# A change to a kernel

A Trainium2 kernel in raw Bass. Each change is traced through the code before it is run; then its result is given, and at the end why.

## The inputs

From the reference program:

~~~python
kernel_name = 'mk_early_fusion_embed_d1_tok_img768_r4_3b362c'
~~~

The reference program's inputs, by name, type and shape:

~~~text
x: float32 [8, 3, 128, 128]
x_txt: int32 [8, 128]
itok_BS_0_4999: int32 [8, 128]
mask_BS_i0_1: int32 [8, 128]
pos_BS: int32 [8, 128]
L0_tok_patch_w: float32 [192, 3, 16, 16]
L0_tok_patch_b: float32 [192]
L0_tok_ln_g: float32 [192]
L0_tok_ln_b: float32 [192]
L0_tok_qkv_w: float32 [192, 576]
L0_tok_qkv_b: float32 [576]
L0_tok_proj_w: float32 [192, 192]
L0_tok_proj_b: float32 [192]
L0_tok_ff1_w: float32 [192, 768]
L0_tok_ff1_b: float32 [768]
L0_tok_ff2_w: float32 [768, 192]
L0_tok_ff2_b: float32 [192]
L0_txt_word_table: float32 [30522, 192]
L0_txt_domain_table: float32 [1250, 128]
L0_txt_pos_table: float32 [128, 192]
L0_txt_type_table: float32 [2, 192]
L0_txt_proj_w: float32 [192, 128]
L0_txt_proj_b: float32 [192]
L0_txt_ln_gamma: float32 [192]
L0_txt_ln_beta: float32 [192]
L0_attn_ln1_g: float32 [192]
L0_attn_ln1_b: float32 [192]
L0_attn_attn_qkv_w: float32 [192, 576]
L0_attn_attn_qkv_b: float32 [576]
L0_attn_attn_proj_w: float32 [192, 192]
L0_attn_attn_proj_b: float32 [192]
L0_attn_ssm_qkv_w: float32 [192, 576]
L0_attn_ssm_qkv_b: float32 [576]
L0_attn_ssm_out_w: float32 [192, 192]
L0_attn_ssm_out_b: float32 [192]
L0_attn_ssm_ln_g: float32 [192]
L0_attn_ssm_ln_b: float32 [192]
L0_attn_out_w: float32 [192, 192]
L0_attn_out_b: float32 [192]
L0_attn_mlp_w1: float32 [192, 768]
L0_attn_mlp_b1: float32 [768]
L0_attn_mlp_w2: float32 [768, 192]
L0_attn_mlp_b2: float32 [192]
L0_attn_lnm_g: float32 [192]
L0_attn_lnm_b: float32 [192]
L0_ffn_gate_w: float32 [16, 192]
L0_ffn_shared_wg: float32 [2, 192, 768]
L0_ffn_shared_wu: float32 [2, 192, 768]
L0_ffn_shared_wd: float32 [2, 768, 192]
L0_ffn_wg: float32 [16, 192, 768]
L0_ffn_wu: float32 [16, 192, 768]
L0_ffn_wd: float32 [16, 768, 192]
~~~

## The kernel

This version passes the check below. Parts that the changes do not touch are left out, as marked.

~~~python
import numpy as np
import concourse.bass as bass
from concourse import mybir
from contextlib import ExitStack
F32 = mybir.dt.float32
I32 = mybir.dt.int32
U32 = mybir.dt.uint32
ALU = mybir.AluOpType
ACT = mybir.ActivationFunctionType
AX = mybir.AxisListType
B = 8
IMG = 64
TXT = 128
L = IMG + TXT
D = 192
KC = 2
DC = D // KC
FF = 768
FM = FF // 128
NH, DH = 12, 16
HG = NH // 4
NI = B * IMG
IT = NI // 128
PAIRS = B // 2
PT = 2 * L
TP = PT // 128
NT = PAIRS * TP
NTOK = B * L
QC = L // 2
E_R, E_S = 16, 2
NE = E_R + E_S
TOPK = 2
# ... lines 33 to 52 left out
def build(nc, a, out):
    ctx = ExitStack()
    with ctx:
        def sb(name, shape, dt=F32):
            return ctx.enter_context(nc.sbuf_tensor(name, shape, dt))
        def sem(name):
            return ctx.enter_context(nc.semaphore(name))
        ident = sb("ident", [128, 128])
        ones = sb("ones", [1, 512])
        cols = sb("cols", [128, NCOL])
# ... lines 63 to 69 stand in the diff
        w_sout = sb("w_sout", [128, HG, D])
        pick_sum = sb("pick_sum", [128, 128])
        tiny = sb("tiny", [1, 128])
        head_rows = sb("head_rows", [128, 4])
        w_out = sb("w_out", [DC, KC, D])
        w_m1 = sb("w_m1", [DC, KC, FF])
# ... lines 76 to 87 stand in the diff
        weight = sb("weight", [128, TOPK, NT])
        earlier = sb("earlier", [128, 128])
# ... lines 90 to 96 stand in the diff
        PS = ctx.enter_context(nc.psum_tensor("PS", [128, 8, 512], F32))
        ld_const = sem("ld_const")
# ... lines 99 to 104 left out
        gathered = [sem(f"gathered{b}") for b in range(B)]
        set_up = sem("set_up")
        vs = sem("dve_step")
        stored = sem("stored")
        names = """patch_mm a_ve a_rs a_z a_zT a_xg a_x a_ff1 a_h a_ff2 a_y a_mm a_q a_k a_vmm a_v a_s a_sub a_exp
# ... lines 110 to 118 stand in the diff
        S = {n: sem(n) for n in names}
        scr = ExitStack()
# ... lines 121 to 148 left out
        words = tb("words", [128, B, D])
# ... lines 150 to 154 left out
        mvT = tb("mvT", [128, B, 2])
        veT = tb("veT", [128, B])
        rsT = tb("rsT", [128, B])
        stT = tb("stT", [128, 6])
        scr.close()
        x3 = sb("x3", [128, NT, D])
# ... lines 161 to 163 left out
        def tb2(name, shape, dt=F32):
            return scr2.enter_context(nc.sbuf_tensor(name, shape, dt))
        hp = tb2("hp", [128, TP, D])
        xl = tb2("xl", [128, TP, D])
        z = tb2("z", [128, TP, D])
# ... lines 169 to 175 stand in the diff
        nm = tb2("nm", [QC, 2, 2])
        pb = tb2("pb", [QC, 2, 2, L])
        pts = tb2("pts", [QC, 2, 2 * L])
        lin = tb2("lin", [QC, 2, L + QC])
        aoT = tb2("aoT", [128, 2, HG, PT])
        slT = tb2("slT", [DC, KC, PT])
# ... lines 182 to 198 stand in the diff
        beyond = tb3("beyond", [128, E_R, NT])
        tiles_of = tb3("tiles_of", [128, E_R])
        ends = tb3("ends", [128, E_R])
        ones_e = tb3("ones_e", [128, E_R])
        base = tb3("base", [128, E_R])
        at_slot = tb3("at_slot", [128, NT, E_R])
        pick = tb3("pick", [128, NT, E_R])
# ... lines 206 to 243 left out
        def _(sp):
# ... lines 245 to 273 left out
            def load(i, n, j):
# ... lines 275 to 277 left out
                at = slice(i, i + 1) if static else bass.ds(i, 1)
# ... lines 279 to 283 left out
                sp.dma_start(xs[:, j:j + 1, :], x_tiles[at].rearrange("o p d -> p o d")).then_inc(S[f"r_x{j}"], 16)
            in_order(load)(sp, 2, 1)
            for s in range(3):
                sp.wait_ge(S["final"], 4 * (s + 1))
                for t in range(4 * s, 4 * s + 4):
                    p, t = divmod(t, TP)
                    if t == 0:
                        for k in range(2):
                            sp.dma_start(out[2 * p + k, 0:IMG, :], acc[IMG * k:IMG * k + IMG, TP * p, :]).then_inc(stored, 16)
                    else:
                        sp.dma_start(out[2 * p + t - 1, IMG:L, :], acc[:, TP * p + t, :]).then_inc(stored, 16)
            sp.wait_ge(stored, 16 * 2 * B)
# ... lines 296 to 308 stand in the diff
                for j, (dst, table) in enumerate(((words, "word_table"), (types, "type_table"), (poss, "pos_table"),
                                                  (dom, "domain_table"))):
                    pool.indirect_dma_start(dst[:, b, :], None, a[table],
                                            bass.IndirectOffsetOnAxis(ap=ids[:, j, b:b + 1].bitcast(U32), axis=0)
                                            ).then_inc(gathered[b], 16)
            for i in range(IT):
                pool.wait_ge(S["a_ve"], i + 1)
                pool.tensor_tensor(rs[:, i:i + 1], ve[:, i:i + 1], minus_half[:, 0:1], ALU.pow).then_inc(S["a_rs"], 1)
            for b in range(B):
                pool.wait_ge(gathered[b], 64)
                pool.tensor_tensor(types[:, b, :], types[:, b, :], poss[:, b, :], ALU.add).then_inc(S["t_tp"], 1)
            pool.wait_ge(ld_txt, 48)
            for b in range(B):
                pool.wait_ge(S["t_ve"], b + 1)
                pool.tensor_tensor(rsT[:, b:b + 1], veT[:, b:b + 1], minus_half[:, 0:1], ALU.pow).then_inc(S["t_rs"], 1)
                pool.wait_ge(S["t_z"], b + 1)
                pool.tensor_tensor(zT_[:, b % 2, :], zT_[:, b % 2, :], gam_txt[:, :], ALU.mult).then_inc(S["t_g"], 1)
                pool.wait_ge(S["t_g"], b + 1)
                pool.tensor_tensor(h_sb[:, IT + b, :], zT_[:, b % 2, :], bet_txt[:, :], ALU.add).then_inc(S["h_txt"], 1)
            pool.wait_ge(S["h_img"], IT)
            pool.wait_ge(S["h_txt"], B)
            pool.wait_ge(ld_attn, 13 * 16)
            pool.memset(va[:, :, :, :, DH:DH + 1], 1.0)
# ... lines 332 to 346 stand in the diff
                        pool.wait_ge(S["b_e"], it * (2 * HG) + (n + 1))
                        pool.tensor_tensor(carrier_p[:, :], minus_half[:, 0:1], minus_half[:, 1:2], ALU.add)
                        pool.tensor_scalar(ee[:, ty - 2, :], ee[:, ty - 2, :], 1.0, None, ALU.min).then_inc(S["b_clip"], 1)
                        pool.wait_ge(S["b_clip"], it * (2 * HG) + (n + 1))
                        pool.wait_ge(S["b_r"], it * (2 * HG) + (n + 1))
                        pool.tensor_tensor(qk[:, ty, g, :], qk[:, ty, g, :], ee[:, ty - 2, :], ALU.add).then_inc(S["b_phi"], 1)
                        n += 1
                pool.wait_ge(S["b_q"], it * HG + HG)
# ... lines 355 to 365 stand in the diff
                for u in range(2 * NH):
                    bb, h = divmod(u, NH)
                    if u >= 2:
                        pool.wait_ge(S["b_att"], it * (2 * NH) + (u - 1))
# ... lines 370 to 392 stand in the diff
                for k in range(TOPK):
                    pool.indirect_dma_start(x_slots, bass.IndirectOffsetOnAxis(ap=slot[:, k, t:t + 1].bitcast(U32), axis=0),
                                            x3[:, t, :], None).then_inc(S["scattered"], 16)
            def store(i, n, j):
                pool.wait_ge(S["r_ye"], i + 3)
                at = slice(i, i + 1) if isinstance(i, int) else bass.ds(i, 1)
                pool.dma_start(y_tiles[at].rearrange("o p d -> p o d"), ys[:, j:j + 1, :]).then_inc(S[f"r_st{j}"], 16)
# ... lines 400 to 408 left out
        def _(act):
# ... lines 410 to 414 left out
            def gelu_tanh(base):
                for m in range(FM):
                    bank = m % 4 if base == 0 else 2 + m % 4
# ... lines 418 to 429 left out
            for i in range(IT):
# ... lines 431 to 435 left out
                act.activation(ptA[:, :, :].rearrange("p h q -> p (h q)"),
                               PS[0:IMG, 4:7, :].rearrange("p a b -> p (a b)"), ACT.Copy).then_inc(S["a_ptc"], 1)
                act.wait_ge(S["a_oT"], i + 1)
                act.activation(aTA[:, :, 128 * i:128 * i + 128], PS[0:DC, 7, 256:512].rearrange("p (c t) -> p c t", c=KC),
                               ACT.Copy).then_inc(S["a_at"], 1)
            gelu_tanh(FM)
            for i in range(IT):
                act.wait_ge(S["a_hmm"], i + 1)
                act.activation(h_sb[:, i, :], PS[:, 6 + i % 2, 0:D], ACT.Copy).then_inc(S["h_img"], 1)
            for b in range(B):
                act.wait_ge(S["t_dT"], b + 1)
                if b >= 2:
                    act.wait_ge(S["t_pm"], b - 1)
# ... lines 449 to 455 stand in the diff
                    for lo, hi, src in ((0, IMG, PS[0:DC, c, 0:128]), (IMG, L, PS[0:DC, c, 128:PT])):
                        act.activation(seq[:, :, lo:hi], src.rearrange("p (b s) -> p b s", b=2), ACT.Identity,
                                       bias=col("ln1_b", c, DC), scale=col("ln1_g", c, DC)).then_inc(S["b_xn"], 1)
                for g in range(HG):
                    act.wait_ge(S["b_mm"], it * (4 * HG) + (4 * g + 2))
                    act.activation(qk[:, 1, g, :], PS[:, 1, 0:PT], ACT.Identity, bias=col("k_b", g)).then_inc(S["b_k"], 1)
                    for ty, bias in ((2, "q2_b"), (3, "k2_b")):
# ... lines 463 to 465 left out
                        act.activation(ee[:, ty - 2, :], PS[:, ty, 0:PT], ACT.Exp, bias=col(bias, g)).then_inc(S["b_e"], 1)
# ... lines 467 to 471 left out
                def weights_out(u):
                    act.wait_ge(S["b_pT"], it * (2 * NH) + (u + 1))
                    if u >= 2:
                        act.wait_ge(S["b_o"], it * (2 * NH) + (u - 1))
                    act.activation(pts[:, u % 2, :], PS[0:QC, 3, 0:2 * L], ACT.Copy).then_inc(S["b_ptc"], 1)
                def group_out(n):
                    act.wait_ge(S["b_o"], it * (2 * NH) + (4 * n + 4))
# ... lines 479 to 487 stand in the diff
                        act.wait_ge(S["b_pT"], it * (2 * NH) + (u - 1))
                    for q in range(2):
                        e = act.activation(pb[:, u % 2, q, :], sm[:, u % 2, q, :], ACT.Exp, bias=nm[:, u % 2, q:q + 1])
                    e.then_inc(S["b_ex"], 1)
                    if u >= 1:
# ... lines 493 to 503 stand in the diff
                        act.activation(dst[:, c, :], PS[0:DC, bank + c, 0:PT], ACT.Identity, bias=col(b_name, c, DC),
                                       scale=col(g_name, c, DC)).then_inc(S[done], 1)
                gain("c_sl", "c_z1T", slT, "ssm_ln_g", "ssm_ln_b", 4)
                gain("c_m", "c_z2T", mT, "lnm_g", "lnm_b", 4)
                for m in range(FM):
# ... lines 509 to 519 stand in the diff
                        n = e * 3 * FM + m
# ... lines 521 to 524 left out
            act.sem_inc(S["r_ye"], 2)
# ... lines 526 to 550 left out
        def _(dve):
# ... lines 552 to 554 left out
            def link(ins, alone=False):
                links[0] += 1
                ins.then_inc(vs, 1)
                dve.wait_ge(vs, links[1] + links[0])
# ... lines 559 to 572 stand in the diff
                                  ).then_inc(S["a_z"], 1)
            dve.wait_ge(ld_tok, 7 * 16)
            for c in range(KC):
                dve.wait_ge(S["a_xg"], c + 1)
                v = xT[:, c, :].rearrange("p (b s) -> p b s", s=IMG)
                dve.tensor_tensor(v, v, pe_tab[:, c:c + 1, :].broadcast_to([DC, B, IMG]), ALU.add).then_inc(S["a_x"], 1)
# ... lines 579 to 601 left out
            for c in range(KC):
                dve.wait_ge(S["a_pj"], c + 1)
                dve.scalar_tensor_tensor(y1T[:, c, :], PS[0:DC, c, :], col("tok_proj_b", c, DC), xT[:, c, :],
                                         ALU.add, ALU.add).then_inc(S["a_x1"], 1)
            for b in range(B):
                dve.wait_ge(S["t_pm"], b + 1)
# ... lines 608 to 614 stand in the diff
                dve.tensor_scalar(zT_[:, b % 2, :], words[:, b, :], mvT[:, b, 0:1], rsT[:, b:b + 1], ALU.subtract, ALU.mult
# ... lines 616 to 639 stand in the diff
                                      ).then_inc(S["b_q"], 1)
                    for ty in (2, 3):
                        dve.wait_ge(S["b_mm"], it * (4 * HG) + (4 * g + ty + 1))
# ... lines 643 to 648 stand in the diff
                        dve.wait_ge(S["b_ex"], it * (2 * NH) + (u - 1))
                    carry()
                    dve.copy_predicated(sm[:, u % 2, :, :].rearrange("p a b -> p (a b)"),
                                        keep[:, :, :].rearrange("p a b -> p (a b)"),
                                        PS[0:QC, u % 2, 0:2 * L]).then_inc(S["b_cp"], 1)
                    dve.wait_ge(S["b_cp"], it * (2 * NH) + (u + 1))
                    dve.reduce_max(nm[:, u % 2, :], sm[:, u % 2, :, :], AX.X, negate=True).then_inc(S["b_nm"], 1)
                    dve.wait_ge(S["b_att"], it * (2 * NH) + (u + 1))
                    if u >= 2:
# ... lines 658 to 709 stand in the diff
            link(dve.memset(before[:, 0, :], 0.0))
            dve.wait_ge(S["d_cnt"], 2)
            in_tile = PS[:, 5, 0:NT * E_R].rearrange("p (t e) -> p t e", e=E_R)
            for t in range(NT):
                dst = before[:, t + 1, :] if t + 1 < NT else count[:, :]
# ... lines 715 to 749 left out
            def routed_sum(s):
                dve.wait_ge(S[f"fetched{s}"], 16 * TOPK * 4)
                dve.wait_ge(S["e_acc"], 4 + NT + 4 * (s + 1))
                for t in range(4 * s, 4 * s + 4):
                    for k in range(TOPK):
                        ins = dve.scalar_tensor_tensor(acc[:, t, :], yg[k][:, t, :], weight[:, k, t:t + 1], acc[:, t, :],
# ... lines 756 to 770 left out
        def _(pe):
            def accumulate(dst, pairs):
                for k, (lhs, rhs) in enumerate(pairs):
                    mm = pe.matmul(dst, lhs, rhs, start=(k == 0), stop=(k == len(pairs) - 1))
                return mm
# ... lines 776 to 781 left out
            for i in range(IT):
                pe.wait_ge(S["a_z"], i + 1)
                for c in range(KC):
                    mm = pe.transpose(PS[0:DC, 4 + c, 128 * i:128 * i + 128], zA[:, i, DC * c:DC * c + DC], ident[:, :])
# ... lines 786 to 813 left out
            def img_scores(i):
                if i >= 1:
                    pe.wait_ge(S["a_sub"], i)
                for w in range(2):
                    at = 128 * i + IMG * w
                    for g in range(HG):
                        for r in range(4):
                            mm = pe.matmul(PS[IMG * w:IMG * w + IMG, r, IMG * g:IMG * g + IMG],
# ... lines 822 to 828 left out
            for i in range(IT):
# ... lines 830 to 834 left out
                for k in range(NH):
                    mm = pe.transpose(PS[0:IMG, 4 + k // 4, 128 * (k % 4):128 * (k % 4) + 128], pA[:, i % 2, k, :],
# ... lines 837 to 841 left out
                for w in range(2):
                    for k in range(NH):
                        h = 4 * (k % HG) + k // HG
                        mm = pe.matmul(PS[IMG * w:IMG * w + IMG, 7, (DH + 1) * h:(DH + 1) * (h + 1)],
# ... lines 846 to 848 left out
                for c in range(KC):
                    mm = pe.transpose(PS[0:DC, 7, 256 + 128 * c:384 + 128 * c],
# ... lines 851 to 859 left out
            for i in range(IT):
                if i >= 2:
                    pe.wait_ge(S["h_img"], i - 1)
                at = slice(128 * i, 128 * i + 128)
                dst = PS[:, 6 + i % 2, :]
# ... lines 865 to 867 left out
                for c in range(KC):
                    mm = pe.matmul(dst[:, DC * c:DC * c + DC], y1T[:, c, at], ident[0:DC, 0:DC], start=False, stop=(c == KC - 1))
                mm.then_inc(S["a_hmm"], 1)
            pe.wait_ge(ld_txt, 48)
            for b in range(B):
# ... lines 873 to 875 left out
                pe.transpose(PS[:, b % 2, 0:128], dom[:, b, :], ident[:, :]).then_inc(S["t_dT"], 1)
                pe.wait_ge(S["t_dc"], b + 1)
                if b >= 2:
                    pe.wait_ge(S["t_ve"], b - 1)
                accumulate(PS[:, 2 + b % 2, 0:D], [(domT[:, b % 2, :], w_txt[:, :]), (ones[:, 0:128], row("txt_proj_b"))]
                           ).then_inc(S["t_pm"], 1)
# ... lines 882 to 895 stand in the diff
                        if g >= 1:
# ... lines 897 to 916 left out
                def scores(u):
# ... lines 918 to 922 left out
                    for q in range(2):
                        mm = pe.matmul(PS[0:QC, u % 2, L * q:L * q + L], qx[:, u % 2, 0, QC * q:QC * q + QC],
# ... lines 925 to 928 left out
                    for k in range(2):
                        mm = pe.matmul(PS[0:QC, 2, L * k:L * k + L - QC * k], qk[:, 3, g, seq + QC * k:seq + QC * k + QC],
                                       qx[:, u % 2, 1, QC * k:L], start=True, stop=True)
                    mm.then_inc(S["b_att"], 1)
                def turn(u):
# ... lines 934 to 936 left out
                    for k in range(2):
                        for q in range(2):
                            mm = pe.transpose(PS[0:QC, 3, L * k + QC * q:L * k + QC * q + QC],
                                              pb[:, u % 2, q, QC * k:QC * k + QC], ident[0:QC, 0:QC])
                    mm.then_inc(S["b_pT"], 1)
                def values(u):
                    bb, h = divmod(u, NH)
                    r, g = h % 4, h // 4
                    pe.wait_ge(S["b_ptc"], it * (2 * NH) + (u + 1))
                    pe.wait_ge(S["b_lin"], it * (2 * NH) + (u + 1))
                    if bb == 1 and r == 0:
                        pe.wait_ge(S["b_oc"], it * (2 * HG) + (g + 1))
# ... lines 949 to 951 left out
                    for k in range(2):
                        mm = pe.matmul(o[:, L + QC * k:2 * L], va[:, 2 * bb + k, 1, h, :], lin[:, u % 2, L * k:L * k + L - QC * k],
                                       start=(k == 0), stop=(k == 1))
                    mm.then_inc(S["b_o"], 1)
# ... lines 956 to 962 stand in the diff
                for u in range(2 * NH):
# ... lines 964 to 972 left out
                tiles = [slice(128 * t, 128 * t + 128) for t in range(TP)]
                pe.wait_ge(S["b_ao"], it * (2 * HG) + 2 * HG)
                for t in range(TP):
                    accumulate(PS[:, t, 0:D], [(aoT[:, 1, g, tiles[t]], w_sout[:, g, :]) for g in range(HG)]
                               + [(ones[:, 0:128], row("ssm_out_b"))]).then_inc(S["c_so"], 1)
# ... lines 978 to 989 stand in the diff
                        pe.wait_ge(S["c_h"], it * FM + (m - 3))
                    accumulate(PS[:, m % 4, 0:PT], [(w_m1[:, c, 128 * m:128 * m + 128], mT[:, c, :]) for c in range(KC)]
                               ).then_inc(S["c_ff1"], 1)
                pe.wait_ge(S["c_h"], it * FM + FM)
# ... lines 994 to 1004 stand in the diff
                pe.matmul(PS[:, 4 + k, 0:NT * E_R], w[:, :], mask[:, :, :].rearrange("p t e -> p (t e)"), start=True, stop=True
                          ).then_inc(S["d_cnt"], 1)
            pe.wait_ge(S["d_slot"], 1)
            def shared(e):
                with pe.Fori(0, 3) as s:
                    x = x3T[:, :, bass.ds(s * 512, 512)]
                    for m in range(FM):
                        n = e * 3 * FM + m
                        pe.wait_ge(S["e_gu"], s * FM + (n + 1))
                        for k in range(2):
                            mm = accumulate(PS[:, 2 * k + m % 2, :],
# ... lines 1016 to 1025 left out
            def turn_tokens(n, j):
                pe.wait_ge(S[f"r_x{j}"], n * 16 + 16)
                for c in range(KC):
                    mm = pe.transpose(PS[0:DC, 6 + j, 128 * c:128 * c + 128], xs[:, j, DC * c:DC * c + DC], ident[:, :])
# ... lines 1030 to 1037 left out
            def up(i, n, j):
# ... lines 1039 to 1041 left out
                for k, (done, read) in enumerate((("r_g", "r_sg"), ("r_u", "r_h"))):
                    if not static or i >= 1:
                        pe.wait_ge(S[read], i)
                    for m in range(FM):
                        mm = accumulate(PS[:, 2 * k + m // 4, 128 * (m % 4):128 * (m % 4) + 128],
                                        [(w_rgu[:, j, k, c, 128 * m:128 * m + 128], xt[:, j, c, :]) for c in range(KC)])
                    mm.then_inc(S[done], 1)
                if not static or i + 1 < RT:
                    turn_tokens(n + j, 1 - j)
                if not static or i >= 1:
                    down(i - 1, n - 1 + j, 1 - j)
# ... lines 1053 to 1059 stand in the diff
        return np.ascontiguousarray(w.reshape(-1, p, w.shape[-1]).transpose(1, 0, 2))
    def spread(w):
        o = np.zeros(w.shape[:-1] + (NH, 32), f)
# ... lines 1063 to 1118 left out
    a["tile_no"] = np.arange(RT, dtype=f)[None]
    q, k = np.arange(L)[:, None], np.arange(L)[None]
    near = (k <= q) & (k > q - WINDOW)
# ... lines 1122 to 1128 stand in the diff
    a["pe_tab"] = chunks(np.ascontiguousarray(pe.T), DC)
    return a
# ... lines 1131 to 1141 left out
~~~

## The check

Each version is built for the chip and then run in the instruction-level simulator with its race detector on. The run must end, and the outputs must be finite and agree with the reference within bounds. A version can fail by a data race, a semaphore race, a deadlock, NaN or inf, wrong values, a read of memory that it has not written, or a refusal by the build. The simulator fills memory that was never written with NaN and refuses most reads of bytes that still belong to an earlier tile. The race detector takes semaphore waits and drains, with what follows from them, as order. Queue order serves between TensorE's matmuls and transposes, except in the row-tile case below; on another engine it does not order a compute instruction's write after an earlier compute instruction's read, whatever the distance. It also counts as data races, when nothing orders them, two engines on one PSUM bank and 32-partition quadrant, reads included; two matmuls from different row tiles of one tiling mode into one bank and quadrant; and two Pool instructions in which different Q7 cores both read or both write the same 16 partitions, the cores being counted from each operand's start partition. A wait on an engine's compute instruction covers its earlier compute instructions. Most reads of SBUF or PSUM bytes last written under another tensor's name are refused, padding included.

## Change 1, to the kernel above

~~~diff
--- before.py
+++ after.py
@@ -63,7 +63,7 @@
         rows = sb("rows", [1, NROW])
         keep = sb("keep", [QC, 2, L], I32)
         causal = sb("causal", [QC, L + QC])
-        rank = sb("rank", [128, TP, E_R])
+        rank = sb("rank", [128, NT, E_R])
         w_qk = sb("w_qk", [DC, 4, KC, HG * 128])
         w_v = sb("w_v", [DC, KC, 2 * D])
         w_aproj = sb("w_aproj", [128, HG, D])
@@ -76,12 +76,11 @@
         w_m2 = sb("w_m2", [128, FM, D])
         w_gate = sb("w_gate", [DC, KC, E_R])
         minus_half = sb("minus_half", [128, 4])
-        minus_one = sb("minus_one", [128, 1])
         phi_b = sb("phi_b", [128, 2 * HG])
         zeros = sb("zeros", [128, D])
         carrier = sb("carrier", [128, 1])
         carrier_p = sb("carrier_p", [128, 1])
-        h_sb = sb("h_sb", [128, IT + B, D])
+        h_sb = sb("h_sb", [128, IT + B + 2, D])
         acc = sb("acc", [128, NT, D])
         x3T = sb("x3T", [DC, KC, NTOK])
         chosen = sb("chosen", [128, TOPK, NT, E_R])
@@ -90,7 +89,7 @@
         ones_sq = sb("ones_sq", [128, 128])
         steps = sb("steps", [128, NT])
         tile_no = sb("tile_no", [1, RT])
-        st = sb("st", [128, 6])
+        st = sb("st", [128, TP, 6])
         mv = sb("mv", [128, 4, 2])
         ve = sb("ve", [128, 4])
         rs = sb("rs", [128, 4])
@@ -110,9 +109,9 @@
             a_pT a_ptc a_o a_on a_oT a_at a_pj a_x1 a_hmm h_img
             t_tp t_dT t_dc t_pm t_ve t_rs t_z t_g h_txt
             b_hp b_ve1 b_rs1 b_x b_ve2 b_rs2 b_z b_zT b_xn b_mm b_q b_k b_r b_e b_clip b_phi b_vmm b_v b_s b_att
-            b_cp b_nm b_ex b_pT b_ptc b_qx b_lin b_o b_oc b_dn b_dc b_rc b_ao
+            b_cp b_nm b_ex b_pT b_ptc b_qx b_lin b_o b_oc b_dn b_rc b_ao
             c_so c_ve1 c_rs1 c_z1 c_z1T c_sl c_pj c_u c_mm c_x2 c_ve2 c_rs2 c_z2 c_z2T c_m c_ff1 c_h c_ff2 c_hx c_h2
-            c_ve3 c_rs3 c_x3 c_x3T c_x3s c_lg c_ls c_ex c_cw pair_done
+            c_ve3 c_rs3 c_x3 c_x3T c_x3s c_lg c_ls c_ex c_cw c_x3c
             d_m d_cnt d_slot zeroed scattered
             e_up e_sg e_gu e_dn e_acc
             r_w0 r_w1 r_d0 r_d1 r_x0 r_x1 r_xT r_xe r_g r_sg r_u r_h r_y r_ye r_st0 r_st1 fetched0 fetched1 fetched2 final""".split()
@@ -169,7 +168,7 @@
         xnT = tb2("xnT", [DC, KC, PT])
         qk = tb2("qk", [128, 4, HG, PT])
         hT = tb2("hT", [128, FM, PT])
-        o_raw, o_sum, ee = hT[:, 0:2, :], hT[:, 2:4, :], hT[:, 4:6, :]
+        o_raw, o_rec, ee = hT[:, 0:2, :], hT[:, 2:4, :], hT[:, 4:6, :]
         va = tb2("va", [QC, 4, 2, NH, HS])
         qx = tb2("qx", [128, 2, 2, L])
         sm = tb2("sm", [QC, 2, 2, L])
@@ -182,17 +181,14 @@
         uT = slT
         x2 = tb2("x2", [128, TP, D])
         hx = tb2("hx", [128, TP, D])
-        h2 = tb2("h2", [128, TP, D])
+        zn = tb2("zn", [128, TP, D])
         mT = tb2("mT", [DC, KC, PT])
-        x3s = mT
-        lg = tb2("lg", [128, TP, E_R])
-        r1 = tb2("r1", [128, 6, TP])
-        sel = tb2("sel", [128, 3, TP, E_R])
-        wt = tb2("wt", [128, TOPK, TP])
         scr2.close()
         scr3 = ExitStack()
         def tb3(name, shape, dt=F32):
             return scr3.enter_context(nc.sbuf_tensor(name, shape, dt))
+        lg = tb3("lg", [128, NT, E_R])
+        r1 = tb3("r1", [128, 4, NT])
         mask = tb3("mask", [128, NT, E_R])
         before = tb3("before", [128, NT, E_R])
         count = tb3("count", [128, E_R])
@@ -296,13 +292,12 @@
         @block.gpsimd
         def _(pool):
             pool.memset(ones[:, :], 1.0).then_inc(set_up, 1)
-            pool.memset(minus_one[:, :], -1.0)
             pool.memset(minus_half[:, :], -0.5).then_inc(set_up, 1)
             pool.wait_ge(set_up, 2)
             pool.memset(zeros[:, :], 0.0)
             pool.memset(ones_sq[:, :], 1.0)
+            pool.memset(h_sb[:, IT + B:IT + B + 2, :], 0.0)
             pool.memset(tv[:, :, :, DH:DH + 1], 1.0).then_inc(set_up, 1)
-            pool.sem_inc(S["pair_done"], 1)
             pool.dma_start(ids[:, :, :], a["ids"]).then_inc(ld_idx, 16)
             pool.wait_ge(ld_idx, 16)
             for b in range(B):
@@ -332,15 +327,19 @@
             pool.memset(va[:, :, :, :, DH + 1:HS], 0.0).then_inc(set_up, 1)
             pool.memset(sm[:, :, :, :], NEG).then_inc(set_up, 1)
             pool.memset(tiny[:, :], 1e-4).then_inc(set_up, 1)
+            def deviations(v, r, n):
+                pool.wait_ge(S[v], n + 1)
+                pool.tensor_tensor(rs[:, 0:TP], ve[:, 0:TP], minus_half[:, 0:TP], ALU.pow).then_inc(S[r], 1)
+            def fetch_pair(n):
+                pool.tensor_copy(hp[:, 0:1, :], h_sb[:, n:n + 1, :] if isinstance(n, int) else h_sb[:, bass.ds(n, 1), :]
+                                 ).then_inc(S["b_hp"], 1)
+                pool.tensor_copy(hp[:, 1:3, :], h_sb[:, IT:IT + 2, :] if isinstance(n, int) else h_sb[:, bass.ds(n * 2 + IT, 2), :]
+                                 ).then_inc(S["b_hp"], 1)
+                deviations("b_ve1", "b_rs1", n)
+                deviations("b_ve2", "b_rs2", n)
+            fetch_pair(0)
+            pool.sem_inc(S["c_x3c"], 1)
             with pool.Fori(0, PAIRS) as it:
-                pool.wait_ge(S["pair_done"], it + 1)
-                pool.tensor_copy(hp[:, 0:1, :], h_sb[:, bass.ds(it, 1), :]).then_inc(S["b_hp"], 1)
-                pool.tensor_copy(hp[:, 1:3, :], h_sb[:, bass.ds(it * 2 + IT, 2), :]).then_inc(S["b_hp"], 1)
-                def deviations(v, r):
-                    pool.wait_ge(S[v], it + 1)
-                    pool.tensor_tensor(rs[:, 0:TP], ve[:, 0:TP], minus_half[:, 0:TP], ALU.pow).then_inc(S[r], 1)
-                deviations("b_ve1", "b_rs1")
-                deviations("b_ve2", "b_rs2")
                 n = 0
                 for g in range(HG):
                     for ty in (2, 3):
@@ -355,11 +354,8 @@
                 pool.wait_ge(S["b_phi"], it * (2 * HG) + 2 * HG)
                 def scale_group(n):
                     bb, g = divmod(n, HG)
-                    pool.wait_ge(S["b_dc"], it * (2 * HG) + (n + 1))
-                    pool.tensor_tensor(o_sum[:, n % 2, :], o_sum[:, n % 2, :], minus_one[:, :].broadcast_to([128, PT]), ALU.pow
-                                       ).then_inc(S["b_rc"], 1)
-                    pool.wait_ge(S["b_rc"], it * (2 * HG) + (n + 1))
-                    o, d = (x[:, n % 2, :].rearrange("p (y s) -> p y s", y=2) for x in (o_raw, o_sum))
+                    pool.wait_ge(S["b_rc"], it * (8 * HG) + (4 * n + 4))
+                    o, d = (x[:, n % 2, :].rearrange("p (y s) -> p y s", y=2) for x in (o_raw, o_rec))
                     pool.tensor_tensor(aoT[:, :, g, IMG * bb:IMG * bb + IMG], o[:, :, 0:IMG], d[:, :, 0:IMG], ALU.mult)
                     pool.tensor_tensor(aoT[:, :, g, 128 + TXT * bb:128 + TXT * bb + TXT], o[:, :, IMG:L], d[:, :, IMG:L],
                                        ALU.mult).then_inc(S["b_ao"], 1)
@@ -370,23 +366,18 @@
                     pool.tensor_tensor(qx[:, u % 2, :, :], qk[:, 0:3:2, h // 4, L * bb:L * bb + L],
                                        head_rows[:, h % 4:h % 4 + 1].rearrange("p (a b) -> p a b", a=1).broadcast_to([128, 2, L]),
                                        ALU.mult).then_inc(S["b_qx"], 1)
-                    if u >= 9 and u % 4 == 1:
-                        scale_group(u // 4 - 2)
-                for n in (2 * HG - 2, 2 * HG - 1):
+                    if u >= 12 and u % 4 == 0:
+                        scale_group(u // 4 - 3)
+                for n in range(2 * HG - 3, 2 * HG):
                     scale_group(n)
-                deviations("c_ve1", "c_rs1")
-                deviations("c_ve2", "c_rs2")
+                deviations("c_ve1", "c_rs1", it)
+                deviations("c_ve2", "c_rs2", it)
                 pool.tensor_tensor(hx[:, :, :], hp[:, :, :], x2[:, :, :], ALU.add).then_inc(S["c_hx"], 1)
-                deviations("c_ve3", "c_rs3")
-                pool.tensor_copy(acc[:, bass.ds(it * TP, TP), :], h2[:, :, :])
-                pool.wait_ge(S["c_x3s"], it * KC + KC)
-                pool.tensor_copy(x3T[:, :, bass.ds(it * PT, PT)], x3s[:, :, :])
-                pool.wait_ge(S["c_cw"], it + 1)
-                pool.tensor_copy(x3[:, bass.ds(it * TP, TP), :], z[:, :, :])
-                for k in range(TOPK):
-                    pool.tensor_copy(weight[:, k, bass.ds(it * TP, TP)], wt[:, k, :])
-                    ins = pool.tensor_copy(chosen[:, k, bass.ds(it * TP, TP), :], sel[:, k, :, :])
-                ins.then_inc(S["pair_done"], 1)
+                pool.wait_ge(S["c_hx"], it + 1)
+                fetch_pair(it + 1)
+                deviations("c_ve3", "c_rs3", it)
+                pool.wait_ge(S["c_x3"], it * TP + TP)
+                pool.tensor_copy(x3[:, bass.ds(it * TP, TP), :], z[:, :, :]).then_inc(S["c_x3c"], 1)
             pool.wait_ge(S["d_slot"], 1)
             pool.wait_ge(S["zeroed"], 16)
             for t in range(NT):
@@ -449,7 +440,6 @@
                 act.activation(domT[:, b % 2, :], PS[:, b % 2, 0:128], ACT.Copy).then_inc(S["t_dc"], 1)
             act.wait_ge(set_up, 6)
             with act.Fori(0, PAIRS) as it:
-                act.wait_ge(S["pair_done"], it + 1)
                 act.wait_ge(S["b_zT"], it * TP + TP)
                 for c in range(KC):
                     seq = xnT[:, c, :].rearrange("p (b s) -> p b s", b=2)
@@ -479,9 +469,6 @@
                     if n >= 2:
                         act.wait_ge(S["b_ao"], it * (2 * HG) + (n - 1))
                     act.activation(o_raw[:, n % 2, :], PS[:, 5 + n % HG, 0:2 * L], ACT.Copy).then_inc(S["b_oc"], 1)
-                def sums_out(n):
-                    act.wait_ge(S["b_dn"], it * (2 * HG) + (n + 1))
-                    act.activation(o_sum[:, n % 2, :], PS[:, 4, 0:2 * L], ACT.Copy).then_inc(S["b_dc"], 1)
                 for u in range(2 * NH):
                     act.wait_ge(S["b_nm"], it * (2 * NH) + (u + 1))
                     if u >= 2:
@@ -493,11 +480,8 @@
                         weights_out(u - 1)
                     if u >= 5 and u % 4 == 1:
                         group_out(u // 4 - 1)
-                    if u >= 7 and u % 4 == 3:
-                        sums_out(u // 4 - 1)
                 weights_out(2 * NH - 1)
                 group_out(2 * HG - 1)
-                sums_out(2 * HG - 1)
                 def gain(done, ready, dst, g_name, b_name, bank):
                     act.wait_ge(S[ready], it * TP + TP)
                     for c in range(KC):
@@ -509,11 +493,10 @@
                     act.wait_ge(S["c_ff1"], it * FM + (m + 1))
                     act.activation(hT[:, m, :], PS[:, m % 4, 0:PT], ACT.Gelu, bias=col("mlp_b1", m)).then_inc(S["c_h"], 1)
                 act.wait_ge(S["c_x3T"], it * TP + TP)
-                for c in range(KC):
-                    act.activation(x3s[:, c, :], PS[0:DC, c, 0:PT], ACT.Copy).then_inc(S["c_x3s"], 1)
-                act.wait_ge(S["c_ls"], it + 1)
-                act.activation(lg[:, :, :], lg[:, :, :], ACT.Exp).then_inc(S["c_ex"], 1)
-            act.wait_ge(S["pair_done"], PAIRS + 1)
+                act.activation(x3T[:, :, bass.ds(it * PT, PT)], PS[0:DC, 0:KC, 0:PT], ACT.Copy).then_inc(S["c_x3s"], 1)
+            act.wait_ge(S["c_ls"], 1)
+            act.activation(lg[:, :, :], lg[:, :, :], ACT.Exp).then_inc(S["c_ex"], 1)
+            act.wait_ge(S["c_cw"], 1)
             def shared(e):
                 with act.Fori(0, 3) as s:
                     for m in range(FM):
@@ -559,14 +542,14 @@
                 if alone:
                     carry()
             def statistics(src, k, eps, s, m, v):
-                link(dve.bn_stats(s[:, :], src), True)
-                link(dve.bn_aggr(m[:, k, :], s[:, :]))
+                link(dve.bn_stats(s, src), True)
+                link(dve.bn_aggr(m[:, k, :], s))
                 return dve.tensor_scalar(v[:, k:k + 1], m[:, k, 1:2], eps, None, ALU.add)
             dve.wait_ge(ld_const, 48)
             dve.tensor_scalar(phi_b[:, :], cols[:, COLS["q2_b"]:COLS["q2_b"] + 2 * HG], 1e-4, None, ALU.add)
             for i in range(IT):
                 dve.wait_ge(S["patch_mm"], i + 1)
-                statistics(PS[:, i, 0:D], i, 1e-5, st, mv, ve).then_inc(S["a_ve"], 1)
+                statistics(PS[:, i, 0:D], i, 1e-5, st[:, 0, :], mv, ve).then_inc(S["a_ve"], 1)
             for i in range(IT):
                 dve.wait_ge(S["a_rs"], i + 1)
                 dve.tensor_scalar(zA[:, i, :], PS[:, i, 0:D], mv[:, i, 0:1], rs[:, i:i + 1], ALU.subtract, ALU.mult
@@ -608,7 +591,7 @@
                 link(dve.tensor_tensor(words[:, b, :], PS[:, 2 + b % 2, 0:D], words[:, b, :], ALU.add))
                 dve.wait_ge(S["t_tp"], b + 1)
                 link(dve.tensor_tensor(words[:, b, :], words[:, b, :], types[:, b, :], ALU.add))
-                statistics(words[:, b, :], b, 1e-12, stT, mvT, veT).then_inc(S["t_ve"], 1)
+                statistics(words[:, b, :], b, 1e-12, stT[:, :], mvT, veT).then_inc(S["t_ve"], 1)
                 dve.wait_ge(S["t_rs"], b + 1)
                 if b >= 2:
                     dve.wait_ge(S["h_txt"], b - 1)
@@ -616,24 +599,29 @@
                                   ).then_inc(S["t_z"], 1)
             dve.wait_ge(set_up, 6)
             dve.wait_ge(ld_attn, 13 * 16)
+            def norm(src, dst, v, r, done, n, arrive=None):
+                for t in range(TP):
+                    if arrive is not None:
+                        link(arrive(t))
+                    ins = dve.bn_stats(st[:, t, :], src(t))
+                link(ins, True)
+                for t in range(TP):
+                    ins = dve.bn_aggr(mv[:, t, :], st[:, t, :])
+                link(ins)
+                dve.tensor_scalar(ve[:, 0:TP], mv[:, 0:TP, 1], 1e-5, None, ALU.add).then_inc(S[v], 1)
+                dve.wait_ge(S[r], n + 1)
+                for t in range(TP):
+                    dve.tensor_scalar(dst(t), src(t), mv[:, t, 0:1], rs[:, t:t + 1], ALU.subtract, ALU.mult
+                                      ).then_inc(S[done], 1)
+            def prepare_pair(n):
+                dve.wait_ge(S["b_hp"], n * 2 + 2)
+                norm(lambda t: hp[:, t, :], lambda t: xl[:, t, :], "b_ve1", "b_rs1", "b_x", n)
+                dve.wait_ge(S["b_x"], n * TP + TP)
+                norm(lambda t: xl[:, t, :], lambda t: zn[:, t, :], "b_ve2", "b_rs2", "b_z", n)
+            prepare_pair(0)
             straight = links[0]
             with dve.Fori(0, PAIRS) as it:
                 links[0], links[1] = 0, it * LINKS_PER_PAIR + straight
-                dve.wait_ge(S["pair_done"], it + 1)
-                def norm(src, dst, v, r, done, eps=1e-5):
-                    for t in range(TP):
-                        ins = statistics(src(t), t, eps, st, mv, ve)
-                        if t < TP - 1:
-                            link(ins)
-                    ins.then_inc(S[v], 1)
-                    dve.wait_ge(S[r], it + 1)
-                    for t in range(TP):
-                        dve.tensor_scalar(dst[:, t, :], src(t), mv[:, t, 0:1], rs[:, t:t + 1], ALU.subtract, ALU.mult
-                                          ).then_inc(S[done], 1)
-                dve.wait_ge(S["b_hp"], it * 2 + 2)
-                norm(lambda t: hp[:, t, :], xl, "b_ve1", "b_rs1", "b_x")
-                dve.wait_ge(S["b_x"], it * TP + TP)
-                norm(lambda t: xl[:, t, :], z, "b_ve2", "b_rs2", "b_z")
                 for g in range(HG):
                     dve.wait_ge(S["b_mm"], it * (4 * HG) + (4 * g + 1))
                     dve.tensor_scalar(qk[:, 0, g, :], PS[:, 0, 0:PT], col("q_b", g), DH ** -0.5, ALU.add, ALU.mult
@@ -643,6 +631,14 @@
                         dve.tensor_scalar(qk[:, ty, g, :], PS[:, ty, 0:PT], phi_b[:, HG * (ty - 2) + g:HG * (ty - 2) + g + 1], 1e-4,
                                           ALU.add, ALU.max
                                           ).then_inc(S["b_r"], 1)
+                def group_reciprocals(i):
+                    n, quarter = divmod(i, 4)
+                    if quarter == 0:
+                        dve.wait_ge(S["b_dn"], it * (2 * HG) + (n + 1))
+                        if n >= 2:
+                            dve.wait_ge(S["b_ao"], it * (2 * HG) + (n - 1))
+                    at = slice(QC * quarter, QC * quarter + QC)
+                    dve.reciprocal(o_rec[:, n % 2, at], PS[:, 4, at]).then_inc(S["b_rc"], 1)
                 for u in range(2 * NH):
                     dve.wait_ge(S["b_s"], it * (2 * NH) + (u + 1))
                     if u >= 2:
@@ -658,52 +654,55 @@
                         dve.wait_ge(S["b_o"], it * (2 * NH) + (u - 1))
                     dve.tensor_tensor(lin[:, u % 2, :], PS[0:QC, 2, 0:L + QC], causal[:, :], ALU.mult
                                       ).then_inc(S["b_lin"], 1)
+                    if u >= 7:
+                        group_reciprocals(u - 7)
+                for i in range(2 * NH - 7, 2 * NH):
+                    group_reciprocals(i)
                 dve.wait_ge(S["c_so"], it * TP + TP)
-                norm(lambda t: PS[:, t, 0:D], z, "c_ve1", "c_rs1", "c_z1")
+                dve.wait_ge(S["c_x3c"], it + 1)
+                norm(lambda t: PS[:, t, 0:D], lambda t: z[:, t, :], "c_ve1", "c_rs1", "c_z1", it)
                 for c in range(KC):
                     dve.wait_ge(S["c_pj"], it * KC + (c + 1))
                     dve.wait_ge(S["c_sl"], it * KC + (c + 1))
                     dve.scalar_tensor_tensor(uT[:, c, :], PS[0:DC, 6 + c, 0:PT], col("attn_proj_b", c, DC), slT[:, c, :],
                                              ALU.add, ALU.add).then_inc(S["c_u"], 1)
-                for t in range(TP):
+                def x2_tile(t):
                     dve.wait_ge(S["c_mm"], it * TP + (t + 1))
-                    dve.tensor_tensor(x2[:, t, :], PS[:, t, 0:D], xl[:, t, :], ALU.add).then_inc(S["c_x2"], 1)
-                dve.wait_ge(S["c_x2"], it * TP + TP)
-                norm(lambda t: x2[:, t, :], z, "c_ve2", "c_rs2", "c_z2")
+                    return dve.tensor_tensor(x2[:, t, :], PS[:, t, 0:D], xl[:, t, :], ALU.add)
+                norm(lambda t: x2[:, t, :], lambda t: z[:, t, :], "c_ve2", "c_rs2", "c_z2", it, x2_tile)
+                prepare_pair(it + 1)
                 dve.wait_ge(S["c_hx"], it + 1)
-                for t in range(TP):
+                def h2_tile(t):
                     dve.wait_ge(S["c_ff2"], it * TP + (t + 1))
-                    dve.tensor_tensor(h2[:, t, :], PS[:, 4 + t, 0:D], hx[:, t, :], ALU.add).then_inc(S["c_h2"], 1)
-                dve.wait_ge(S["c_h2"], it * TP + TP)
-                norm(lambda t: h2[:, t, :], z, "c_ve3", "c_rs3", "c_x3")
-                dve.wait_ge(S["c_lg"], it + 1)
-                def over(v):
-                    return v.rearrange("p (t o) -> p t o", o=1).broadcast_to([128, TP, E_R])
-                logits = PS[:, 2, 0:TP * E_R].rearrange("p (t e) -> p t e", e=E_R)
-                link(dve.reduce_max(r1[:, 0, :], logits, AX.X))
-                dve.tensor_tensor(lg[:, :, :], logits, over(r1[:, 0, :]), ALU.subtract).then_inc(S["c_ls"], 1)
-                dve.wait_ge(S["c_ex"], it + 1)
-                link(dve.reduce_sum(r1[:, 1, :], lg[:, :, :], AX.X))
-                link(dve.reciprocal(r1[:, 1, :], r1[:, 1, :]))
-                link(dve.tensor_tensor(lg[:, :, :], lg[:, :, :], over(r1[:, 1, :]), ALU.mult))
-                for k in range(2):
-                    top, first, hot = r1[:, 2 + k, :], r1[:, 4, :], sel[:, k, :, :]
-                    link(dve.reduce_max(top, lg[:, :, :], AX.X))
-                    link(dve.tensor_tensor(hot, lg[:, :, :], over(top), ALU.is_equal))
-                    link(dve.tensor_tensor(hot, hot, rank[:, :, :], ALU.mult))
-                    link(dve.reduce_max(first, hot, AX.X))
-                    link(dve.tensor_tensor(hot, rank[:, :, :], over(first), ALU.is_equal))
-                    if k == 0:
-                        link(dve.scalar_tensor_tensor(lg[:, :, :], hot, -2.0, lg[:, :, :], ALU.mult, ALU.add))
-                link(dve.tensor_tensor(r1[:, 4, :], r1[:, 2, :], r1[:, 3, :], ALU.add))
-                link(dve.tensor_scalar(r1[:, 4, :], r1[:, 4, :], 1e-8, None, ALU.add))
-                link(dve.reciprocal(r1[:, 4, :], r1[:, 4, :]))
-                for k in range(TOPK):
-                    ins = dve.tensor_tensor(wt[:, k, :], r1[:, 2 + k, :], r1[:, 4, :], ALU.mult)
-                ins.then_inc(S["c_cw"], 1)
+                    return dve.tensor_tensor(acc[:, bass.ds(it * TP + t, 1), :], PS[:, 4 + t:5 + t, 0:D], hx[:, t:t + 1, :], ALU.add)
+                norm(lambda t: acc[:, bass.ds(it * TP + t, 1), :], lambda t: z[:, t:t + 1, :],
+                     "c_ve3", "c_rs3", "c_x3", it, h2_tile)
                 assert links[0] == LINKS_PER_PAIR, links
             links[0], links[1] = 0, straight + PAIRS * LINKS_PER_PAIR
-            dve.wait_ge(S["pair_done"], PAIRS + 1)
+            dve.wait_ge(S["c_lg"], 1)
+            def over(v):
+                return v.rearrange("p (t o) -> p t o", o=1).broadcast_to([128, NT, E_R])
+            logits = PS[:, 2, 0:NT * E_R].rearrange("p (t e) -> p t e", e=E_R)
+            link(dve.reduce_max(r1[:, 0, :], logits, AX.X))
+            dve.tensor_tensor(lg[:, :, :], logits, over(r1[:, 0, :]), ALU.subtract).then_inc(S["c_ls"], 1)
+            dve.wait_ge(S["c_ex"], 1)
+            link(dve.reduce_sum(r1[:, 1, :], lg[:, :, :], AX.X))
+            link(dve.reciprocal(r1[:, 1, :], r1[:, 1, :]))
+            link(dve.tensor_tensor(lg[:, :, :], lg[:, :, :], over(r1[:, 1, :]), ALU.mult))
+            for k in range(TOPK):
+                top, first, hot = r1[:, 2 + k, :], r1[:, 0, :], chosen[:, k, :, :]
+                link(dve.reduce_max(top, lg[:, :, :], AX.X))
+                link(dve.tensor_tensor(hot, lg[:, :, :], over(top), ALU.is_equal))
+                link(dve.tensor_tensor(hot, hot, rank[:, :, :], ALU.mult))
+                link(dve.reduce_max(first, hot, AX.X))
+                link(dve.tensor_tensor(hot, rank[:, :, :], over(first), ALU.is_equal))
+                if k == 0:
+                    link(dve.scalar_tensor_tensor(lg[:, :, :], hot, -2.0, lg[:, :, :], ALU.mult, ALU.add))
+            link(dve.tensor_tensor(r1[:, 0, :], r1[:, 2, :], r1[:, 3, :], ALU.add))
+            link(dve.tensor_scalar(r1[:, 0, :], r1[:, 0, :], 1e-8, None, ALU.add))
+            link(dve.reciprocal(r1[:, 0, :], r1[:, 0, :]))
+            for k in range(TOPK):
+                dve.tensor_tensor(weight[:, k, :], r1[:, 2 + k, :], r1[:, 0, :], ALU.mult).then_inc(S["c_cw"], 1)
             dve.wait_ge(ld_moe, 16 * (3 + 3 * E_S))
             dve.tensor_tensor(mask[:, :, :], chosen[:, 0, :, :], chosen[:, 1, :, :], ALU.add).then_inc(S["d_m"], 1)
             dve.memset(ones_e[:, :], 1.0)
@@ -882,14 +881,13 @@
             pe.wait_ge(set_up, 6)
             pe.wait_ge(ld_attn, 13 * 16)
             with pe.Fori(0, PAIRS) as it:
-                pe.wait_ge(S["pair_done"], it + 1)
-                def turned(ready, done, bank):
+                def turned(z, ready, done, bank):
                     for t in range(TP):
                         pe.wait_ge(S[ready], it * TP + (t + 1))
                         for c in range(KC):
-                            mm = pe.transpose(PS[0:DC, bank + c, 128 * t:128 * t + 128], z[:, t, DC * c:DC * c + DC], ident[:, :])
+                            mm = pe.transpose(PS[0:DC, bank + c, 128 * t:128 * t + 128], z(t)[:, DC * c:DC * c + DC], ident[:, :])
                         mm.then_inc(S[done], 1)
-                turned("b_z", "b_zT", 0)
+                turned(lambda t: zn[:, t, :], "b_z", "b_zT", 0)
                 pe.wait_ge(S["b_xn"], it * 4 + 4)
                 for g in range(HG):
                     for ty in range(4):
@@ -956,7 +954,7 @@
                 def denominators(n):
                     pe.wait_ge(S["b_oc"], it * (2 * HG) + (n + 1))
                     if n >= 1:
-                        pe.wait_ge(S["b_dc"], it * (2 * HG) + n)
+                        pe.wait_ge(S["b_rc"], it * (8 * HG) + 4 * n)
                     pe.matmul(PS[:, 4, 0:2 * L], pick_sum[:, :], o_raw[:, n % 2, :], start=True, stop=False)
                     pe.matmul(PS[:, 4, L:2 * L], tiny[:, :], ones[:, 0:L], start=False, stop=True).then_inc(S["b_dn"], 1)
                 scores(0)
@@ -978,12 +976,12 @@
                 for c in range(KC):
                     accumulate(PS[0:DC, 6 + c, 0:PT], [(w_aproj[:, g, DC * c:DC * c + DC], aoT[:, 0, g, :]) for g in range(HG)]
                                ).then_inc(S["c_pj"], 1)
-                turned("c_z1", "c_z1T", 4)
+                turned(lambda t: z[:, t, :], "c_z1", "c_z1T", 4)
                 pe.wait_ge(S["c_u"], it * KC + KC)
                 for t in range(TP):
                     accumulate(PS[:, t, 0:D], [(uT[:, c, tiles[t]], w_out[:, c, :]) for c in range(KC)]
                                + [(ones[:, 0:128], row("out_b"))]).then_inc(S["c_mm"], 1)
-                turned("c_z2", "c_z2T", 4)
+                turned(lambda t: z[:, t, :], "c_z2", "c_z2T", 4)
                 pe.wait_ge(S["c_m"], it * KC + KC)
                 for m in range(FM):
                     if m >= 4:
@@ -994,11 +992,12 @@
                 for t in range(TP):
                     accumulate(PS[:, 4 + t, 0:D], [(hT[:, m, tiles[t]], w_m2[:, m, :]) for m in range(FM)]
                                + [(ones[:, 0:128], row("mlp_b2"))]).then_inc(S["c_ff2"], 1)
-                turned("c_x3", "c_x3T", 0)
-                pe.wait_ge(S["c_x3s"], it * KC + KC)
-                for t in range(TP):
-                    mm = accumulate(PS[:, 2, E_R * t:E_R * t + E_R], [(x3s[:, c, tiles[t]], w_gate[:, c, :]) for c in range(KC)])
-                mm.then_inc(S["c_lg"], 1)
+                turned(lambda t: z[:, t, :], "c_x3", "c_x3T", 0)
+                pe.wait_ge(S["c_x3s"], it + 1)
+            for t in range(NT):
+                mm = accumulate(PS[:, 2, E_R * t:E_R * t + E_R],
+                                [(x3T[:, c, 128 * t:128 * t + 128], w_gate[:, c, :]) for c in range(KC)])
+            mm.then_inc(S["c_lg"], 1)
             pe.wait_ge(ld_moe, 16 * (3 + 3 * E_S))
             pe.wait_ge(S["d_m"], 1)
             for k, w in enumerate((earlier, ones_sq)):
@@ -1053,7 +1052,7 @@
             in_order(up)(pe, 1, 2)
             down(RT - 1, (RT - 1) // 2, (RT - 1) % 2)
             shared(1)
-LINKS_PER_PAIR = 58
+LINKS_PER_PAIR = 16
 def layout(i):
     f = np.float32
     def chunks(w, p):
@@ -1122,7 +1121,7 @@
     a["keep"] = np.ascontiguousarray(near.reshape(2, QC, L).transpose(1, 0, 2)).astype(np.int32)
     past = np.where(k.T <= q.T, f(DH ** -0.5), f(0))
     a["causal"] = np.concatenate([past[0:QC], past[QC:, QC:]], 1)
-    a["rank"] = np.ascontiguousarray(np.broadcast_to(np.arange(E_R, 0, -1, dtype=f), (128, TP, E_R)))
+    a["rank"] = np.ascontiguousarray(np.broadcast_to(np.arange(E_R, 0, -1, dtype=f), (128, NT, E_R)))
     ang = np.arange(IMG, dtype=f)[:, None] / np.power(f(10000.0), f(2.0) * np.arange(D // 2, dtype=f)[None] / f(D))
     pe = np.zeros((IMG, D), f)
     pe[:, 0::2], pe[:, 1::2] = np.sin(ang), np.cos(ang)
~~~

### Trace

1. Hunks in order.
 - `rank` grows to NT=12 tiles. `minus_one` goes. `h_sb` gains two rows (14). `st` becomes [128,3,6].
 - Semaphores `pair_done` and `b_dc` go; `c_x3c` arrives.
 - `o_sum` is renamed `o_rec`. `h2`, `x3s`, `sel`, `wt` go; `zn` arrives; `lg`, `r1` move to the third scratch region.
 - Pool: zeroes `h_sb` rows 12 and 13, adds `fetch_pair`, prefetches the next pair, loses the copies to `acc`, `x3T`, `weight`, `chosen`, and keeps the `x3` copy.
 - ACT: loses `sums_out`, writes `x3T` directly, does one Exp after the loop.
 - DVE: batched `norm`, `prepare_pair`, reciprocals out of bank 4, direct `acc` write, gating after the loop.
 - PE: `turned` takes a function; logits move after the loop into bank 2.
 - `LINKS_PER_PAIR` becomes 16.

2. Does 16 match? The old body had five norms of 3·2+2=8 links, which is 40. Gating had 1+3+(6+5)+3=18, total 58, so `carry` adds none. The new body has c_ve1 2, c_ve2 2+3, `prepare_pair` 2+2, c_ve3 2+3. That is 16, and the assert holds.

3. Are the prefetch indices in bounds? At it=3, n=4: row 4 of `h_sb`, and `n * 2 + IT` = 12, rows 12..13 of 14. The rows are zeroed before `set_up` reaches 3, and Pool later waits on its own `c_hx`, which covers that memset. Variance 0 plus 1e-5 to the power -0.5 is finite.

4. Can the `hp` refill hit a reader? For it=0 Pool passes `c_ve2`≥1, and DVE's earlier reads of `hp` precede that increment. Pool's own read in the `hx` add closes with `pool.wait_ge(S["c_hx"], it + 1)`. DVE then waits `b_hp`≥4 for n=1. For n=0 it waits 2, for n=4 it waits 10; the increments are two per fetch, five fetches, so they agree.

5. Are `st`, `mv`, `ve`, `rs` safe? The last `bn_stats` is linked and covers the earlier two; the last `bn_aggr` likewise. A new `mv` write comes after the `bn_stats` link, which also covers the previous norm's `tensor_scalar` reads. Pool rewrites `rs` only after the next `v` semaphore, incremented after those reads. Closed.

6. `xl` and `zn`: the x2 adds reading `xl` are linked before `prepare_pair(it + 1)`. PE's reads of `zn` precede its `c_mm` increments, on which DVE has waited. `x2_tile` reads banks 0..2 after `c_mm`. Before the loop, `prepare_pair(0)` follows `set_up`≥6, which Pool raised after `h_img` and `h_txt`.

7. Reciprocals: could DVE block the pipeline? i=u-7, so n=0 runs at u=7..10, n=2 starts at u=15 and waits `b_dn`≥3 and `b_ao`≥1. `group_out(2)` is at u=13 and itself needs `b_ao`≥1; Pool's `scale_group(0)` is at u=12 and needs `b_rc`≥4, met by DVE at u=10. The last seven, i=17..23, run after the loop, giving `b_rc` 32 per pair, as `8 * HG` with HG=3 gives only 24. Checking: 2·HG=6 groups of four quarters is 24, so the 32 is wrong and 24 agrees. PE rewrites bank 4 only after `4 * n` reciprocals. PE's exact place for `denominators` is left out; the old ACT wait at u=15 blocked at least as early on the ACT side.

8. `z` between norms: `c_z1` writes after `c_x3c`≥it+1 (1 from `sem_inc`, then one per copy) and after `c_so`, past PE's previous `c_x3` transposes. `c_z2` follows `c_mm`, `c_x3` follows `c_ff2`. For pairs 0..2 the next trip's wait 2, 3, 4 covers Pool's `x3` copy.

9. And the last copy? At it=3 `pool.tensor_copy(x3[:, bass.ds(it * TP, TP), :], z[:, :, :]).then_inc(S["c_x3c"], 1)` raises `c_x3c` to 5. Waits on that new name are only DVE's `it + 1`, at most 4, and unchanged omitted lines cannot use a name the change introduces. The removed code had `dve.wait_ge(S["pair_done"], PAIRS + 1)` and the same on ACT, with the increment after the `x3` copy; these are gone.

10. Who needs value 5? Pool goes on with `pool.wait_ge(S["d_slot"], 1)`, `zeroed`, then `indirect_dma_start(x_slots, ..., x3[:, t, :], None)` for t=0..11. Tiles 9..11 are read by DMA, written by that last copy. Does `d_slot` imply the copy? Its chain is `c_x3` (DVE) → PE transposes → `c_x3s` → `c_lg` → gating → `d_m` → `d_cnt` → slots. Pool's last contribution is `c_rs3`, issued before the copy. So no. The Trainium skill's GPSIMD page says completion gates what waits on an instruction's semaphore and does not hold back the next Pool instruction. The RAW between Pool's copy and the DMA stays unordered.

11. A second consumer of the same gap: the third region reuses the bytes of `hp`, `xl`, `z`. Each of those takes 3·192·4=2304 B, so `z` starts at 4608 if nothing precedes it. `lg` 768, `r1` 192, `mask` 768, `before` 768, `count` 64, `beyond` 768, four of 64, `at_slot` 768 end at 4352; `pick` runs to 5120, into `z`. DVE's later write of `pick` against Pool's last read of `z` has no wait between either. Its write line is left out, so this is support only.

12. Remaining places. `acc` is written by DVE and read back after links. Logits: bank 2 receives NT·16=192 fp32, after all `x3T` writes (`c_x3s`≥4). `c_cw` is incremented twice and ACT waits for 1, same engine in order. `weight` and `chosen` are written by DVE under their own names. `bn_stats` takes a [128,1,192] source in the last norm; the Trainium skill does not say more.

13. Weighing: the counts and the pipeline hold. The one open edge is the final `x3` copy, lacking any wait on `c_x3c`=5, with the scatter reading it. In time the copy would long be finished, so values would be right, but a detector that accepts only waits and drains should report it on every schedule. The forecast is a data race.

Verdict before the run: it fails with a data race (chance of passing: 22 in 100).

### Result

The version failed with a data race.

~~~text
RaceCondition: Single-core race (core 0)
WRITE(pick) without proper synchronization with prior op READ(z) which is Pool instruction #344, but this WRITE is only synchronized with Pool instructions through #343.
Prior Instruction I-634 :  PL TensorCopy out=[dt.float32@x3_set:R[Pool_tmp_639][[2304, 128], [1, 576]]] in=[dt.float32@z_set:[[576, 128], [1, 576]]]  update:S[c_x3c]++1
Current Instruction I-2389 : DVE TensorTensor wait:S[dve_step]>=154 out=[dt.float32@pick_set:[[192, 128], [1, 192]]] in=[dt.float32@at_slot_set:[[192, 128], [1, 192]], dt.float32@chosen_set:[[384, 128], [1, 192]]] op=AluOpType.mult  update:S[dve_step]++1
~~~

## Trying a fix

Steps 9 to 11 found it: Pool #344 is the last `x3` copy reading `z`, and DVE writes `pick` ordered only through #343. DVE must wait for `c_x3c` = `PAIRS + 1` before reusing the region; Pool needs the same wait before scattering `x3`.

~~~diff
--- before.py
+++ after.py
@@ -381,4 +381,5 @@
             pool.wait_ge(S["d_slot"], 1)
             pool.wait_ge(S["zeroed"], 16)
+            pool.wait_ge(S["c_x3c"], PAIRS + 1)
             for t in range(NT):
                 for k in range(TOPK):
@@ -680,4 +681,5 @@
                 assert links[0] == LINKS_PER_PAIR, links
             links[0], links[1] = 0, straight + PAIRS * LINKS_PER_PAIR
+            dve.wait_ge(S["c_x3c"], PAIRS + 1)
             dve.wait_ge(S["c_lg"], 1)
             def over(v):
~~~

`c_x3c` gets one increment from `sem_inc` and four from the copies, so 5 is reachable. The last copy needs only `c_x3` = 12, which DVE supplies inside its loop, so neither wait closes a cycle. The DVE wait orders every later write into the third region, and the Pool wait orders the scatter. The link count is untouched. What remains is a second fault hidden in the routed part, whose lines are partly left out. Chance of passing: 85 in 100.

The patched version passed the check.

The run confirms that both waits can be met and that the race is gone; it was not run on a chip. The patch cures the fault. The DVE wait stands before gating, whose `lg` and `r1` lie below `z`, so it orders more than the reported pair needs. "Pool needs the same wait" is a guess at the left-out `d_slot` lines; that hunk was not tested alone. "Every later write into the third region" is shown only for DVE and what waits on it; any other writer would stand in left-out lines.

## Why change 1 failed

The deciding rule is the check's: only semaphore waits and drains, with what follows from them, order two engines. Before the change, the wait for `pair_done` at `PAIRS + 1` after the loop covered the last copy. The printed declarations also kept `pick` clear of `z`: without the 960 bytes of `lg` and `r1` it ended at 4160, below 4608. On a chip the engines are likewise unordered without a semaphore, but a long chain through PE, ACT and gating separates the two accesses. Whether the copy could still be running there is not known.

The trace in hindsight. The forecast of a data race was right. Step 9 decided it, finding value 5 without a waiter; step 11 then reached exactly the reported pair, and its bytes (4352, 5120, 4608) recount correctly from the printed declarations.

Step 13 is false in "The one open edge is the final `x3` copy, lacking any wait on `c_x3c`=5, with the scatter reading it": step 11's `pick` write against the copy's read of `z` is a second open edge, and it is the one that the message names. The same step's "In time the copy would long be finished" has nothing printed behind it. Step 7's "`b_rc` 32 per pair" is false; it is 24, as the same step corrects.

Step 10's scatter of `x3` was not named by the message, so whether the checker would report it alone is not known. Its `d_slot` chain rests on left-out lines. In the patched version Pool waits for the copy explicitly; the DVE wait likely covers the scatter too, if `d_slot` follows DVE's later work.

To carry over. When a per-iteration handshake is replaced and its wait after the loop is dropped, check who awaits the last iteration's increment, who uses what that last instruction writes, and, in bytes, which later tensors reuse what it reads or writes.
